# A change to a kernel

A Trainium2 kernel in Tile for eight cores. Each change is traced through the code before it is run; then its result is given, and at the end why.

## The reference

~~~python
import numpy as np
import jax
import jax.numpy as jnp
def _softmax(x, axis=-1):
    return jax.nn.softmax(x, axis=axis)
def _gelu(x):
    return jax.nn.gelu(x, approximate=True)
def _silu(x):
    return jax.nn.silu(x)
def _sigmoid(x):
    return jax.nn.sigmoid(x)
def _layernorm(x, axis=-1, eps=1e-05):
    m = jnp.mean(x, axis=axis, keepdims=True)
    v = jnp.var(x, axis=axis, keepdims=True)
    return (x - m) / jnp.sqrt(v + eps)
def _scatter_add(tgt, idx, src, axis=0):
    return tgt.at[idx].add(src)
def _segment_sum(src, seg, n):
    return jax.ops.segment_sum(src, seg, n)
kernel_name = 'mk_seq_preln_d1_jaxref_r2_728c2d'
def setup_float32(seed: int=0):
    np.random.seed(seed)
    _w = jnp.asarray
    def _L0_attn_setup():
        import jax, jax.numpy as jnp
        import numpy as np
        FP32_EPS = 1.1920929e-07
        def rms_norm(x):
            return x * jax.lax.rsqrt(jnp.mean(x * x, axis=-1, keepdims=True) + FP32_EPS)
        key = jax.random.key(0)
        k1, k2, k3, k4 = jax.random.split(key, 4)
        n_embd, n_qkv = (512, 512)
        B, T = (4, 4096)
        def casted_init(k, out_f, in_f):
            s = 3.0 ** 0.5 * in_f ** (-0.5)
            return jax.random.uniform(k, (out_f, in_f), jnp.float32, -s, s)
        return {'x': jax.random.normal(k1, (B, T, n_embd), jnp.float32), 'w_qkv': casted_init(k2, 3 * n_qkv, n_embd), 'w_swiglu': casted_init(k3, 2 * n_embd, n_qkv), 'w_out': casted_init(k4, n_embd, n_embd)}
    _L0_attn_in = _L0_attn_setup()
    def _L0_ffn_setup():
        import jax, jax.numpy as jnp
        import numpy as np
        E = 8
        K = 2
        B, S, H = (4, 1024, 512)
        key = jax.random.key(0)
        k1, k2, k3 = jax.random.split(key, 3)
        hidden_states = jax.random.normal(k1, (B, S, H), dtype=jnp.float32)
        weight = jax.random.normal(k2, (E, H, H), dtype=jnp.float32) * 0.02
        bias = jnp.zeros((E, H), dtype=jnp.float32)
        router_weight = jax.random.normal(k3, (E, H), dtype=jnp.float32) * 0.01
        router_bias = jnp.zeros((E,), dtype=jnp.float32)
        return {'hidden_states': hidden_states, 'weight': weight, 'bias': bias, 'router_weight': router_weight, 'router_bias': router_bias}
    _L0_ffn_in = _L0_ffn_setup()
    _d = {'L0_attn_x': _L0_attn_in['x'], 'L0_attn_w_qkv': _L0_attn_in['w_qkv'], 'L0_attn_w_swiglu': _L0_attn_in['w_swiglu'], 'L0_attn_w_out': _L0_attn_in['w_out'], 'L0_ffn_weight': _L0_ffn_in['weight'], 'L0_ffn_bias': _L0_ffn_in['bias'], 'L0_ffn_router_weight': _L0_ffn_in['router_weight'], 'L0_ffn_router_bias': _L0_ffn_in['router_bias']}
    _x0 = _d['L0_attn_x']
    _d['L0_attn_x'] = jax.random.normal(jax.random.fold_in(jax.random.key(0), 1), (8, 1024, 512), dtype=_x0.dtype)
    del _x0
    return _d
def reference_float32(L0_attn_x, L0_attn_w_qkv, L0_attn_w_swiglu, L0_attn_w_out, L0_ffn_weight, L0_ffn_bias, L0_ffn_router_weight, L0_ffn_router_bias):
    def _L0_attn_ref(x, w_qkv, w_swiglu, w_out):
        import jax, jax.numpy as jnp
        import numpy as np
        FP32_EPS = 1.1920929e-07
        def rms_norm(x):
            return x * jax.lax.rsqrt(jnp.mean(x * x, axis=-1, keepdims=True) + FP32_EPS)
        qkv = jnp.einsum('btd,ed->bte', rms_norm(x), w_qkv)
        q, k, v = jnp.split(qkv, 3, axis=-1)
        q = rms_norm(q)
        k = rms_norm(k)
        w = jnp.exp(k)
        kv = w * v
        w = jnp.cumsum(w, axis=1)
        kv = jnp.cumsum(kv, axis=1)
        y = kv / (w + 1e-06)
        y = jax.nn.sigmoid(q) * y
        uv = jnp.einsum('bte,fe->btf', y, w_swiglu)
        u, g = jnp.split(uv, 2, axis=-1)
        return x + jnp.einsum('btd,ed->bte', u * jax.nn.silu(g), w_out)
    def _L0_ffn_ref(hidden_states, weight, bias, router_weight, router_bias):
        import jax, jax.numpy as jnp
        import numpy as np
        E = 8
        K = 2
        B, S, H = (4, 1024, 512)
        b, s, h = hidden_states.shape
        flat = hidden_states.reshape(b * s, h)
        logits = flat @ router_weight.T + router_bias
        scores = jax.nn.softmax(logits, axis=-1)
        _, topk_idx = jax.lax.top_k(scores, K)
        y = jnp.einsum('th,ehk->tek', flat, weight) + bias[None]
        sel = jnp.take_along_axis(y, topk_idx[:, :, None], axis=1)
        out = sel.sum(axis=1).reshape(b, s, h)
        return out
    x = L0_attn_x
    x = x + _L0_attn_ref(_layernorm(x, axis=-1), L0_attn_w_qkv, L0_attn_w_swiglu, L0_attn_w_out)
    x = x + _L0_ffn_ref(_layernorm(x, axis=-1), L0_ffn_weight, L0_ffn_bias, L0_ffn_router_weight, L0_ffn_router_bias)
    return x
_drawn_inputs = setup_float32
def setup_float32(seed=0):
    import zlib
    import numpy as np
    out = dict(_drawn_inputs(seed))
    spreads = {'L0_ffn_bias': (0.0, 0.1), 'L0_ffn_router_bias': (0.0, 0.1)}
    factors = {'L0_attn_w_qkv': 2.906}
    for name, (base, spread) in spreads.items():
        noise = np.random.default_rng([zlib.crc32(name.encode()), seed]).standard_normal(out[name].shape)
        drawn = base * np.exp(spread * noise) if base else spread * noise
        out[name] = jnp.asarray(drawn.astype(out[name].dtype))
    for name, factor in factors.items():
        out[name] = (out[name] * factor).astype(out[name].dtype)
    return out
def setup_inputs():
    return {k: jnp.asarray(v).astype(jnp.bfloat16) for k, v in setup_float32(0).items()}
def reference(**inputs):
    out = reference_float32(**{k: v.astype(jnp.float32) for k, v in inputs.items()})
    return jax.tree.map(lambda v: v.astype(jnp.bfloat16), out)
~~~

## The kernel

This version passes the check below. Parts that the changes do not touch are left out, as marked.

~~~python
import numpy as np
import ml_dtypes
from concourse import bass, mybir
from contextlib import ExitStack
BF = mybir.dt.bfloat16
F32 = mybir.dt.float32
U32 = mybir.dt.uint32
ACT = mybir.ActivationFunctionType
ALU = mybir.AluOpType
ET = mybir.EngineType
D = 512
# ... lines 12 to 17 stand in the diff
LAT = 0.2
def input_shard_spec():
    return {"L0_attn_x": (("core_a", "core_b", "hbm"), None, None)}
class Plan:
    def __init__(self, caps):
        self.caps = caps
        self.ops = []
        self.last_w = {}
        self.readers = {}
        self.tag = {}
        self.users = {}
    def op(self, eng, dur, fn, r=(), w=(), alloc=(), prio=0.0, after=0.0):
        i = len(self.ops)
        deps = set()
        for key, tag in alloc:
            self.tag[key] = tag
        for k in r:
            deps.update(self.last_w.get(k, ()))
        for k in w:
            deps.update(self.last_w.get(k, ()))
            deps.update(self.readers.get(k, ()))
        for k in w:
            self.last_w[k] = [i]
            self.readers[k] = []
        for k in r:
            self.readers.setdefault(k, []).append(i)
        for k in set(r) | set(w):
            self.users[k] = self.users.get(k, 0) + 1
        deps.discard(i)
        self.ops.append(dict(eng=eng, dur=dur, fn=fn, deps=deps, keys=set(r) | set(w), alloc=[k for k, _ in alloc], prio=prio, after=after))
        return i
    def order(self):
        ops = self.ops
        n = len(ops)
        fin = [None] * n
        left = [len(o["deps"]) for o in ops]
        succ = [[] for _ in range(n)]
        for i, o in enumerate(ops):
            for d in o["deps"]:
                succ[d].append(i)
        free = {t: [0.0] * c for t, c in self.caps.items()}
        users = dict(self.users)
        lastuse = {}
        eng = {}
        ready = [i for i in range(n) if left[i] == 0]
        seq = []
        while ready:
            best = None
            for i in ready:
                o = ops[i]
                s = max(eng.get(o["eng"], 0.0), o["after"])
                for d in o["deps"]:
                    s = max(s, fin[d] + (LAT if ops[d]["eng"] != o["eng"] else 0.0))
                need = {}
                ok = True
                for k in o["alloc"]:
                    t = self.tag[k]
                    j = need.get(t, 0)
                    need[t] = j + 1
                    f = sorted(free[t])
                    if j >= len(f):
                        ok = False
                        break
                    s = max(s, f[j] + LAT)
                if not ok:
                    continue
# ... lines 84 to 90 stand in the diff
            e = s + o["dur"]
            fin[i] = e
            eng[o["eng"]] = e
            for k in o["alloc"]:
                f = free[self.tag[k]]
                f.remove(min(f))
            for k in o["keys"]:
                lastuse[k] = max(lastuse.get(k, 0.0), e)
                users[k] -= 1
                if users[k] == 0 and k in self.tag:
                    free[self.tag[k]].append(lastuse[k])
            seq.append((s, i))
            for j in succ[i]:
                left[j] -= 1
                if left[j] == 0:
                    ready.append(j)
        assert len(seq) == n
        return [i for _, i in sorted(seq, key=lambda z: z[0])]
def kernel(tc, ins, outs):
    nc = tc.nc
    x_d = ins["L0_attn_x"]
    wqkv_d = ins["L0_attn_w_qkv"]
    wsw_d = ins["L0_attn_w_swiglu"]
    wo_d = ins["L0_attn_w_out"]
    we_d = ins["L0_ffn_weight"]
    be_d = ins["L0_ffn_bias"]
    rw_d = ins["L0_ffn_router_weight"]
    rb_d = ins["L0_ffn_router_bias"]
    out = outs[0]
    p = np.arange(128)
    ident_np = np.eye(128, dtype=np.float32)
    tri_np = (p[:, None] <= p[None, :]).astype(np.float32)
    cst_np = np.concatenate([ident_np, tri_np, 1.0 - tri_np, np.ones((128, 128), np.float32)], axis=1).astype(ml_dtypes.bfloat16)
    sel_np = np.zeros((8, 8, 128), np.float32)
# ... lines 125 to 131 stand in the diff
        b = np.float32(np.asarray(e1).astype(ml_dtypes.bfloat16))
        rows.append(b)
        e1 = np.float32(e1 - b)
    eps_np = np.tile(np.array(rows, np.float32)[:, None], (1, 512)).astype(ml_dtypes.bfloat16)
    cst_d = nc.inline_tensor(cst_np)
# ... lines 137 to 144 stand in the diff
        sp = st.enter_context(tc.sbuf_pool(name="small", bufs=4))
# ... lines 146 to 174 stand in the diff
        xr = x_d[0].rearrange("(t p) d -> p t d", p=128)
        out_r = out[:, :, :].rearrange("r (t p) d -> t p r d", p=128)
# ... lines 177 to 197 stand in the diff
        def wt(key, shape, dt):
            tag = key[0]
            T[key] = wp.tile(shape, dt, name=tag, tag=tag, bufs=CAPS[tag])
            return T[key]
        def ps(key, shape, dt):
            tag = P.tag[key]
            T[key] = pp.tile(shape, dt, name=tag, tag=tag, bufs=CAPS[tag])
            return T[key]
        V, S, G, PE = nc.vector, nc.scalar, nc.gpsimd, nc.tensor
        def small(key, shape, dt=F32, bufs=4):
            T[key] = sp.tile(shape, dt, name=key[0], tag=key[0], bufs=bufs)
            return T[key]
        def cost(e, n, x=1.0):
            return {"A": 0.19 + n * 0.000833, "D": 0.075 + n * 0.00104 * x, "G": 0.12 + n * 0.0017 * x, "P": n * COL}[e]
        def transposes(key, src, rows=128):
            t = ps(key, [128, KC, rows], BF)
            idn = ident if rows == 128 else ident[0:rows, 0:rows]
            for k in range(KC):
                PE.transpose(t[:, k, :], src(k), idn)
        def wtrans(nm, src, rows, scale, eng, dst, sem, after, prio):
            key = ("trw", nm)
            idn = ident if rows == 128 else ident[0:rows, 0:rows]
            def tr():
# ... lines 221 to 236 stand in the diff
        def rsq_ops(o, i, tmp, eps, r, w, prio, n):
            P.op("D", 0.1, lambda: V.tensor_scalar(tmp(), i(), eps, None, ALU.add), r=r, w=[(w, "t")], prio=prio)
            P.op("G", 0.5 + 0.17 * n, lambda: G.tensor_tensor(o(), tmp(), mhalf[:, 0:n], ALU.pow), r=[(w, "t")], w=[w], prio=prio)
        def stats(t0, t1, after, prio):
            n = t1 - t0
            mv = cp.tile([128, n, 2], F32, name=f"mv{t0}")
            s = cp.tile([128, 7, n], F32, name=f"st{t0}")
            for t in range(t0, t1):
                def f(t=t):
                    bs = sp.tile([128, 6], F32, name="bs", tag="bs")
                    V.bn_stats(bs[:], x_sb[:, t, :])
                    V.bn_aggr(mv[:, t - t0, :], bs[:])
                P.op("D", 0.75, f, w=[("mv", t)], after=after, prio=prio)
            m, v = mv[:, :, 0], mv[:, :, 1]
            rstd, sc, nms, rp1, nmr, tmp, tmp2 = (s[:, i, :] for i in range(7))
            a, b = ("rstd", t0), ("rst2", t0)
            rsq_ops(lambda: rstd, lambda: v, lambda: tmp, LN_EPS, [("mv", t) for t in range(t0, t1)], a, prio, n)
            def f1():
                V.tensor_tensor(tmp2, rstd, rstd, ALU.mult)
                V.tensor_tensor(tmp2, tmp2, v, ALU.mult)
            P.op("D", 0.15, f1, r=[a], w=[("q", t0)], prio=prio)
            rsq_ops(lambda: tmp2, lambda: tmp2, lambda: tmp, RMS_EPS, [("q", t0)], b, prio, n)
            def f2():
                V.tensor_tensor(sc, tmp2, rstd, ALU.mult)
                V.scalar_tensor_tensor(nms, m, -1.0, sc, ALU.mult, ALU.mult)
                V.scalar_tensor_tensor(nmr, m, -1.0, rstd, ALU.mult, ALU.mult)
                V.tensor_scalar(rp1, rstd, 1.0, None, ALU.add)
            P.op("D", 0.3, f2, r=[a, b], w=[("stat", t) for t in range(t0, t1)], prio=prio)
            for t in range(t0, t1):
                C[t] = [z[:, t - t0:t - t0 + 1] for z in (sc, nms, rp1, nmr)]
        cc_box = []
# ... lines 268 to 291 stand in the diff
            def k(nm, *a):
                return (nm, t) + a
            def pr(o):
                return b0 + o
            P.op("G", 1.0, lambda: G.tensor_scalar(xall[:, t, :], x_sb[:, t, :], C[t][2], C[t][3], ALU.mult, ALU.add),
                 r=[("stat", t)], w=[k("x2")], prio=pr(5))
            P.op("D", 0.25, lambda: V.tensor_scalar(wt(k("xn"), [128, D], BF)[:], x_sb[:, t, :], C[t][0], C[t][1], ALU.mult, ALU.add),
                 r=[("stat", t)], w=[k("xn")], alloc=[(k("xn"), "xn")], prio=pr(-3))
            P.op("P", cost("P", 512), lambda: transposes(k("trx"), lambda c: T[k("xn")][:, c * 128:(c + 1) * 128]),
                 r=[k("xn")], w=[k("trx")], alloc=[(k("trx"), "tr")], prio=pr(-2))
            P.op("D", 0.35, lambda: V.tensor_copy(wt(k("xnT"), [128, KC, 128], BF)[:], T[k("trx")][:]),
                 r=[k("trx")], w=[k("xnT")], alloc=[(k("xnT"), "xnT")], prio=pr(-1.5))
            def proj(j):
                pq = ps(k("mm", j), [128, D], F32)
                for c in range(KC):
                    PE.matmul(pq[:].rearrange("p (r f) -> p r f", r=8), lhsT=T[k("xnT")][:, c, :], rhs=wqT[j][:, :, c, :], start=(c == 0), stop=(c == KC - 1))
            def square(j, col):
                junk = wp.tile([128, D], BF, name="junk", tag="junk", bufs=1)
                if j == 1:
                    small(k("ms"), [128, 2])
                S.activation(junk[:], T[k("mm", j)][:], ACT.Square, scale=float(D) ** -0.5, accum_out=T[k("ms")][:, col:col + 1])
            def rr():
                r_ = small(k("rr"), [128, 2])
                S.activation(r_[:], T[k("ms")][:], ACT.Ln, bias=bc[:, 0:1])
                S.activation(r_[:], r_[:], ACT.Exp, scale=-0.5)
            for i, j in enumerate((1, 0)):
                P.op("P", cost("P", 2048), lambda j=j: proj(j), r=[k("xnT")] + [("w", ("q", j))], w=[k("mm", j)],
                     alloc=[(k("mm", j), "mm")], prio=pr(i))
                P.op("A", cost("A", 512) + 0.1, lambda j=j: square(j, j), r=[k("mm", j)], w=[k("ms", j)], prio=pr(1 + i))
            P.op("A", 0.4, rr, r=[k("ms", 0), k("ms", 1)], w=[k("rr")], prio=pr(3))
            P.op("P", cost("P", 2048), lambda: proj(2), r=[k("xnT")] + [("w", ("q", 2))], w=[k("mm", 2)],
                 alloc=[(k("mm", 2), "mm")], prio=pr(2))
            P.op("A", cost("A", 512), lambda: S.activation(wt(k("w"), [128, D], BF)[:], T[k("mm", 1)][:], ACT.Exp, scale=T[k("rr")][:, 1:2]),
                 r=[k("rr"), k("mm", 1)], w=[k("w")], alloc=[(k("w"), "w")], prio=pr(3.5))
            P.op("A", cost("A", 512), lambda: S.activation(wt(k("eq"), [128, D], BF)[:], T[k("mm", 0)][:], ACT.Exp, scale=T[k("rr")][:, 0:1]),
                 r=[k("rr"), k("mm", 0)], w=[k("eq")], alloc=[(k("eq"), "eq")], prio=pr(4))
            P.op("D", cost("D", 512), lambda: V.tensor_tensor(wt(k("kv"), [128, D], BF)[:], T[k("w")][:], T[k("mm", 2)][:], ALU.mult),
                 r=[k("w"), k("mm", 2)], w=[k("kv")], alloc=[(k("kv"), "kv")], prio=pr(4))
            def csum(bank, m, src, first):
                if t == 0 and first:
                    if bank is cw:
                        PE.matmul(cw[:], lhsT=ones[0:3, :], rhs=epsr[:], start=True, stop=True, skip_group_check=True)
                    PE.matmul(bank[:], lhsT=m, rhs=src[:], start=(bank is ckv), stop=True, skip_group_check=True)
                else:
                    PE.matmul(bank[:], lhsT=m, rhs=src[:], start=False, stop=True, skip_group_check=True)
            P.op("P", cost("P", 512), lambda: csum(cw, tri, T[k("w")], True), r=[k("w")], w=["cw"], prio=pr(4.5))
            P.op("P", cost("P", 512), lambda: csum(ckv, tri, T[k("kv")], True), r=[k("kv")], w=["ckv"], prio=pr(5))
            P.op("D", cost("D", 512), lambda: V.scalar_tensor_tensor(wt(k("den"), [128, D], F32)[:], T[k("eq")][:], 1.0, cw[:], ALU.add, ALU.mult),
# ... lines 340 to 342 left out
            P.op("D", cost("D", 512), lambda: V.tensor_tensor(wt(k("y"), [128, D], BF)[:], ckv[:], T[k("den")][:], ALU.mult),
                 r=["ckv", k("den")], w=[k("y")], alloc=[(k("y"), "y")], prio=pr(7))
# ... lines 345 to 349 left out
            P.op("D", 0.35, lambda: V.tensor_copy(wt(k("yT"), [128, KC, 128], BF)[:], T[k("try")][:]),
                 r=[k("try")], w=[k("yT")], alloc=[(k("yT"), "yT")], prio=pr(8))
# ... lines 352 to 360 left out
            P.op("D", 0.35, lambda: V.tensor_scalar(T[k("eg")][:], T[k("eg")][:], 1e18, None, ALU.min), w=[k("eg")], prio=pr(10))
# ... lines 362 to 364 left out
            P.op("D", cost("D", 512), lambda: V.tensor_tensor(T[k("sg")][:], T[k("sg")][:], T[k("g")][:], ALU.mult), r=[k("g")], w=[k("sg")], prio=pr(11.5))
            P.op("D", cost("D", 512), lambda: V.tensor_tensor(wt(k("zT"), [128, KC, 128], BF)[:], T[k("sg")][:], T[k("u")][:], ALU.mult),
                 r=[k("u"), k("sg")], w=[k("zT")], alloc=[(k("zT"), "zT")], prio=pr(12))
            def attn():
                pa = ps(k("at"), [128, D], F32)
                for c in range(KC):
                    PE.matmul(pa[:].rearrange("p (r f) -> p r f", r=8), lhsT=T[k("zT")][:, c, :], rhs=woT[:, :, c, :], start=(c == 0), stop=(c == KC - 1))
            P.op("P", cost("P", 2048), attn, r=[k("zT")] + [("w", "o")], w=[k("at")], alloc=[(k("at"), "mm")], prio=pr(12.5))
            x2 = xall[:, t, :]
            def res2():
                V.tensor_tensor(x2, T[k("at")][:], x2, ALU.add)
            P.op("D", cost("D", 512), res2, r=[k("at")], w=[k("x2")], prio=pr(13))
            def bn():
                bs = sp.tile([128, 6], F32, name="bs", tag="bs")
                V.bn_stats(bs[:], x2)
                mv = small(k("mv2"), [128, 2])
                V.bn_aggr(mv[:], bs[:])
            P.op("D", 0.75, bn, r=[k("x2")], w=[k("mv2")], prio=pr(13.5))
            def rs_add():
                V.tensor_scalar(small(k("rt"), [128, 1])[:], T[k("mv2")][:, 1:2], LN_EPS, None, ALU.add)
            def rs_pow():
                G.tensor_tensor(small(k("rs"), [128, 1])[:], T[k("rt")][:], mhalf[:, 0:1], ALU.pow)
            P.op("D", 0.1, rs_add, r=[k("mv2")], w=[k("rt")], prio=pr(13.6))
            P.op("G", 0.7, rs_pow, r=[k("rt")], w=[k("rs")], prio=pr(13.8))
            P.op("D", 0.4, lambda: V.tensor_scalar(wt(k("h"), [128, D], F32)[:], x2, T[k("mv2")][:, 0:1], T[k("rs")][:], ALU.subtract, ALU.mult),
                 r=[k("x2"), k("rs")], w=[k("h")], alloc=[(k("h"), "h")], prio=pr(14))
            P.op("G", 0.6, lambda: G.tensor_copy(wt(k("hi"), [128, D], BF)[:], T[k("h")][:]), r=[k("h")], w=[k("hi")], alloc=[(k("hi"), "hi")], prio=pr(14.2))
            P.op("G", 0.85, lambda: G.tensor_tensor(wt(k("lo"), [128, D], BF)[:], T[k("h")][:], T[k("hi")][:], ALU.subtract),
                 r=[k("h"), k("hi")], w=[k("lo")], alloc=[(k("lo"), "lo")], prio=pr(14.4))
            for i, (nm, src) in enumerate((("hiT", "hi"), ("loT", "lo"))):
                P.op("P", cost("P", 512), lambda nm=nm, src=src: transposes(k("tr" + nm), lambda c: T[k(src)][:, c * 128:(c + 1) * 128]),
                     r=[k(src)], w=[k("tr" + nm)], alloc=[(k("tr" + nm), "tr")], prio=pr(14.6 + .4 * i))
                P.op("A", cost("A", 512), lambda nm=nm: S.copy(wt(k(nm), [128, KC, 128], BF)[:], T[k("tr" + nm)][:]),
                     r=[k("tr" + nm)], w=[k(nm)], alloc=[(k(nm), nm)], prio=pr(14.8 + .4 * i))
            def logits():
                pl = ps(k("pl"), [128, 8], F32)
                for nm, s0 in (("hiT", True), ("loT", False)):
                    for c in range(KC):
                        PE.matmul(pl[:], lhsT=T[k(nm)][:, c, :], rhs=rwT[:, c, :], start=(s0 and c == 0), stop=False)
                PE.matmul(pl[:], lhsT=ones[0:1, :], rhs=rb[:], start=False, stop=True)
            P.op("P", 0.5, logits, r=[k("hiT"), k("loT"), ("rw",)], w=[k("pl")], alloc=[(k("pl"), "tr")], prio=pr(15.5))
            def top():
                lg = small(k("lg"), [128, 8])
                V.tensor_copy(lg[:], T[k("pl")][:])
                mx = small(k("mx"), [128, 8])
                V.max(mx[:], lg[:])
                ix = small(k("ix"), [128, 8], U32)
# ... lines 412 to 427 stand in the diff
                    PE.matmul(pb[:, e, :], lhsT=sel[:, hf * 4 + e, :], rhs=T[k("mT")][:], start=True, stop=True)
            def mbc(hf):
# ... lines 430 to 439 stand in the diff
                    PE.matmul(po[:], lhsT=T[k("mT")][:], rhs=be[:], start=True, stop=False)
                po = T[k("po")]
                for c in range(KC):
                    PE.matmul(po[:], lhsT=T[k("hm", e)][:, c, :], rhs=we[:, e, c, :], start=False, stop=(e == NE - 1 and c == KC - 1))
            for e in range(NE):
                P.op("D", 0.35, lambda e=e: V.tensor_tensor(wt(k("hm", e), [128, KC, 128], BF)[:], T[k("hiT")][:], T[k("mb")][:, e:e + 1, :].broadcast_to([128, KC, 128]), ALU.mult),
                     r=[k("hiT"), k("mb")], w=[k("hm", e)], alloc=[(k("hm", e), "hm")], prio=pr(F + e * 2 - 2))
                P.op("P", cost("P", 2048 + (512 if e == 0 else 0)), lambda e=e: moe(e), r=[k("hm", e), k("mT")], w=[k("po")],
# ... lines 448 to 463 stand in the diff
~~~

## The check

Each version is built for the chip and then run in the instruction-level simulator with its race detector on. The run must end, and the outputs must be finite and agree with the reference within bounds. A version can fail by a data race, a semaphore race, a deadlock, NaN or inf, wrong values, a read of memory that it has not written, or a refusal by the build. The simulator fills memory that was never written with NaN and refuses most reads of bytes that still belong to an earlier tile. Tile gives a tile its slot at its first write; tiles of one tag take their slots in the order in which the code first writes them, while other ready work may be reordered; a deadlock over slots is found when the kernel is built.

## Change 1, to the kernel above

~~~diff
--- before.py
+++ after.py
@@ -12,6 +12,9 @@
 KC = 4
 NT = 8
 NE = 8
+NS = 6
+NJ = 2 * NS + 7
+CAP = NS * 128
 LN_EPS = 1e-5
 RMS_EPS = 1.1920929e-07
 COL = 0.000513
@@ -84,7 +87,7 @@
                 c = (max(s, eng.get(o["eng"], 0.0) + 0.12), o["prio"], i, s)
                 if best is None or c < best:
                     best = c
-            assert best is not None, "stuck"
+            assert best is not None, ("stuck", [(ops[i]["eng"], ops[i]["alloc"], sorted(ops[i]["keys"], key=str)[:4], ops[i]["prio"]) for i in ready][:20], {k: len(v) for k, v in free.items()})
             _, _, i, s = best
             o = ops[i]
             ready.remove(i)
@@ -125,7 +128,10 @@
     for e in range(8):
         sel_np[e, e, :] = 1.0
     sel_np = sel_np.reshape(8, 1024).astype(ml_dtypes.bfloat16)
-    iota_np = np.tile(np.arange(8, dtype=np.float32), (128, 1))
+    iota_np = np.zeros((128, 8 + 48 + NJ * 8), np.float32)
+    iota_np[:, 0:8] = np.arange(8)
+    iota_np[:, 8:8 + 8 * NS] = np.tile(np.arange(NS) * 128.0, 8)
+    iota_np[:, 56:] = np.repeat(np.arange(NJ), 8)
     e1 = np.float32(1e-6)
     rows = []
     for _ in range(3):
@@ -137,8 +143,8 @@
     sel_d = nc.inline_tensor(sel_np)
     eps_d = nc.inline_tensor(eps_np)
     iota_d = nc.inline_tensor(iota_np)
-    CAPS = dict(tr=2, mm=3, po=1, xn=1, xnT=2, junk=1, w=2, eq=2, kv=2, den=2, y=2, yT=2, eg=2, sg=2, zT=2, h=1, hi=2, lo=1,
-                hiT=3, loT=2, mb=2, hm=4, ot=2)
+    CAPS = dict(tr=2, mm=3, po=1, X=5, XT=2, Y=3, Y1=2, mk=2, xn=1, xnT=2, junk=1, w=2, eq=2, kv=2, den=1, y=2, yT=2, eg=1, sg=1, zT=2, h=1, hi=3, lo=1,
+                hiT=3, loT=2, mb=1, hm=3, ot=2)
     with ExitStack() as st:
         cp = st.enter_context(tc.sbuf_pool(name="const", bufs=1))
         wp = st.enter_context(tc.sbuf_pool(name="work", bufs=1))
@@ -146,29 +152,35 @@
         pp = st.enter_context(tc.psum_pool(name="ps", bufs=1))
         cst = cp.tile([128, 512], BF, name="cst")
         sel = cp.tile([8, 8, 128], BF, name="sel")
-        iota = cp.tile([128, 8], F32, name="iota")
+        iota_t = cp.tile([128, 56 + NJ * 8], F32, name="iota")
+        iota = iota_t[:, 0:8]
+        kst = iota_t[:, 8:8 + 8 * NS].rearrange("p (e k) -> p e k", e=8)
+        jst = iota_t[0:1, 56:].rearrange("p (j e) -> p j e", e=8)
         ident, tri, ctri, ones = (cst[:, i * 128:(i + 1) * 128] for i in range(4))
         x_sb = cp.tile([128, NT, D], BF, name="x_sb")
         xall = cp.tile([128, NT, D], F32, name="xall")
         epsr = cp.tile([3, D], BF, name="epsr")
         bc = cp.tile([128, 3], F32, name="bc")
+        cst32 = cp.tile([128, 8], F32, name="cst32")
         mhalf = cp.tile([128, 8], F32, name="mhalf")
         every = [cp.tile([128, 8, D], BF, name=f"ev{t}") for t in range(NT)]
         we = cp.tile([128, NE, KC, D], BF, name="we")
         be = cp.tile([8, D], BF, name="be")
-        rw_n = cp.tile([8, D], BF, name="rw_n")
+        rw_n = wp.tile([128, D], BF, name="rw_n", tag="Y1", bufs=CAPS["Y1"])
         rb = cp.tile([1, 8], BF, name="rb")
         wqT = [cp.tile([128, 8, KC, 64], BF, name=f"wqT{j}") for j in range(3)]
         wswT = cp.tile([128, 8, KC, 128], BF, name="wswT")
         woT = cp.tile([128, 8, KC, 64], BF, name="woT")
-        wq_n = cp.tile([64, 3, D], BF, name="wq_n")
-        wsw_n = cp.tile([128, D], BF, name="wsw_n")
-        wo_n = cp.tile([64, D], BF, name="wo_n")
+        dp = st.enter_context(tc.tile_pool(name="dr", bufs=1, space=bass.MemoryType.DRAM))
+        Xs = dp.tile([8 * CAP + 7 * 128, D], BF, name="Xs")
+        Ys = dp.tile([NJ * 128, D], BF, name="Ys")
+        keep = {}
+        for t in range(NS):
+            keep["m0", t] = cp.tile([128, 8], F32, name=f"m0_{t}")
+            keep["m1", t] = cp.tile([128, 8], F32, name=f"m1_{t}")
+            keep["r", t] = cp.tile([128, 2], F32, name=f"r_{t}")
+        nreg = cp.tile([1, 2 * NJ], mybir.dt.int32, name="nreg")
         mine = {}
-        for j in range(3):
-            mine["q", j] = cp.tile([128, KC, 64], BF, name=f"mq{j}")
-        mine["sw"] = cp.tile([128, KC, 128], BF, name="msw")
-        mine["o"] = cp.tile([128, KC, 64], BF, name="mo")
         rwT = cp.tile([128, KC, 8], BF, name="rwT")
         cw = pp.tile([128, D], F32, name="cw")
         ckv = pp.tile([128, D], F32, name="ckv")
@@ -177,21 +189,31 @@
         pid = nc.sync.partition_id()
         nc.scalar.preload_act_table_set("natural_log_exp_and_others")
         nc.sync.dma_start(out=cst[:], in_=cst_d[:, :])
-        nc.sync.dma_start(out=wq_n[:], in_=wqkv_d[:, :].rearrange("(j q) d -> q j d", j=3)[bass.ds(pid * 64, 64)])
-        nc.sync.dma_start(out=x_sb[:, 0:1], in_=xr[:, 0:1])
+        wq_s = wqkv_d[:, :].rearrange("(j q) d -> q j d", j=3)[bass.ds(pid * 64, 64)]
+        wq_n = []
+        for j in (1, 0, 2):
+            wq_n.append(wp.tile([128, D], BF, name=f"wq_n{j}", tag="X", bufs=CAPS["X"]))
+        wq_n = [wq_n[1], wq_n[0], wq_n[2]]
+        wsw_n = wp.tile([128, D], BF, name="wsw_n", tag="X", bufs=CAPS["X"])
+        wo_n = wp.tile([128, D], BF, name="wo_n", tag="X", bufs=CAPS["X"])
+        for j in (1, 0, 2):
+            nc.sync.dma_start(out=wq_n[j][0:64, :], in_=wq_s[:, j])
+            if j == 1:
+                nc.sync.dma_start(out=x_sb[:, 0:1], in_=xr[:, 0:1])
         nc.sync.dma_start(out=wsw_n[:], in_=wsw_d[bass.ds(pid * 128, 128), :])
-        nc.sync.dma_start(out=wo_n[:], in_=wo_d[bass.ds(pid * 64, 64), :])
+        nc.sync.dma_start(out=wo_n[0:64, :], in_=wo_d[bass.ds(pid * 64, 64), :])
         nc.sync.dma_start(out=x_sb[:, 1:2], in_=xr[:, 1:2])
         nc.sync.dma_start(out=x_sb[:, 2:4], in_=xr[:, 2:4])
         nc.sync.dma_start(out=epsr[:], in_=eps_d[:, :])
-        nc.sync.dma_start(out=rw_n[:], in_=rw_d[:, :])
-        nc.sync.dma_start(out=iota[:], in_=iota_d[:, :])
+        nc.sync.dma_start(out=rw_n[0:8, :], in_=rw_d[:, :])
+        nc.sync.dma_start(out=iota_t[:], in_=iota_d[:, :])
         nc.sync.dma_start(out=sel[:], in_=sel_d[:, :].rearrange("k (e p) -> k e p", e=8))
         nc.sync.dma_start(out=be[:], in_=be_d[:, :])
         nc.sync.dma_start(out=rb[:], in_=rb_d[:].rearrange("(o e) -> o e", o=1))
         for i, b in enumerate((RMS_EPS, 20.0 * 0.6931471805599453 * -1.0, 1.0)):
             nc.vector.memset(bc[:, i:i + 1], b)
         nc.vector.memset(mhalf[:], -0.5)
+        nc.vector.memset(cst32[:], 1.0)
         P = Plan(CAPS)
         T = {}
         C = {}
@@ -221,16 +243,19 @@
                 t = ps(key, [128, KC, rows], BF)
                 for k in range(KC):
                     PE.transpose(t[:, k, :], src(k), idn)
-            P.op("P", 0.5, tr, w=[key], alloc=[(key, "tr")], after=after, prio=prio)
+            mtag = "Y" if nm[0] == "q" else "XT"
+            P.op("L", 0.0, lambda: None, w=[("stg", nm)], alloc=[(("stg", nm), "X")], prio=-9)
+            P.op("P", 0.5, tr, r=[("stg", nm)], w=[key], alloc=[(key, "tr")], after=after, prio=prio)
             def evac():
+                mine[nm] = wp.tile([128, D], BF, name="mine", tag=mtag, bufs=CAPS[mtag])[:, 0:KC * rows].rearrange("p (c f) -> p c f", c=KC)
                 if eng == "D":
-                    V.tensor_scalar(mine[nm][:], T[key][:], scale, None, ALU.mult)
+                    V.tensor_scalar(mine[nm], T[key][:], scale, None, ALU.mult)
                 else:
-                    S.mul(mine[nm][:], T[key][:], scale)
-            P.op(eng, 0.4, evac, r=[key], w=[("mine", nm)], prio=prio)
+                    S.mul(mine[nm], T[key][:], scale)
+            P.op(eng, 0.4, evac, r=[key, ("stg", nm)], w=[("mine", nm)], alloc=[(("mine", nm), mtag)], prio=prio)
             def send():
                 cc = cc_box[0]
-                cc.remote_dma_broadcast_einops(dst[:], mine[nm][:], remote_sem=cc.sems[sem], repeat="R p c f -> S p R c f")
+                cc.remote_dma_broadcast_einops(dst[:], mine[nm], remote_sem=cc.sems[sem], repeat="R p c f -> S p R c f")
                 cc.wait_inc(cc.sems[sem], 16, acquire=[dst[:]])
             P.op("G", 0.4, send, r=[("mine", nm)], w=[("wsent", nm)], prio=prio)
             P.op("X" + str(nm), 3.5, lambda: None, r=[("wsent", nm)], w=[("w", nm)], prio=prio)
@@ -268,24 +293,163 @@
         shared = [w[:] for w in wqT] + [wswT[:], woT[:]] + [e[:] for e in every]
         cc_box.append(st.enter_context(tc.collective(replica_groups=[list(range(8))], shared_outs=shared, sems=5 + NT)))
         for i, j in enumerate((1, 0, 2)):
-            wtrans(("q", j), lambda k, j=j: wq_n[:, j, k * 128:(k + 1) * 128], 64, -1.0 if j == 0 else 1.0, "ADA"[i], wqT[j], j, 3.5, 0 + .1 * i)
+            wtrans(("q", j), lambda k, j=j: wq_n[j][0:64, k * 128:(k + 1) * 128], 64, -1.0 if j == 0 else 1.0, "ADA"[i], wqT[j], j, 3.5, 0 + .1 * i)
         stats(0, 1, 3.5, 1)
         wtrans("sw", lambda k: wsw_n[:, k * 128:(k + 1) * 128], 128, 1.0, "D", wswT, 3, 4.5, 2)
-        wtrans("o", lambda k: wo_n[:, k * 128:(k + 1) * 128], 64, 1.0, "A", woT, 4, 4.5, 2.5)
+        wtrans("o", lambda k: wo_n[0:64, k * 128:(k + 1) * 128], 64, 1.0, "A", woT, 4, 4.5, 2.5)
         stats(1, 2, 5.5, 5)
         stats(2, 4, 6.5, 10)
         for j in range(5):
             def ld(j=j):
                 if j == 0:
                     G.dma_start(out=x_sb[:, 4:8], in_=xr[:, 4:8])
+                    nz = 8 * CAP // 128 + 7
+                    z = wp.tile([128, D], BF, name="zero", tag="ot", bufs=CAPS["ot"])
+                    G.memset(z[:], 0.0)
+                    G.dma_start(out=Xs[:, :].rearrange("(n p) d -> p n d", p=128), in_=z[:].unsqueeze(1).broadcast_to([128, nz, D]))
                 else:
                     G.dma_start(out=we[:, 2 * j - 2:2 * j], in_=we_d[2 * j - 2:2 * j].rearrange("e (k p) n -> p e k n", p=128))
             P.op("G", 0.5, ld, r=[("wsent", "o")], w=[("ld", j)], prio=3 + .1 * j)
         stats(4, 8, 18, 40)
-        P.op("P", 0.15, lambda: transposes(("trw", "rw"), lambda k: rw_n[:, k * 128:(k + 1) * 128], 8), w=[("trw", "rw")], alloc=[(("trw", "rw"), "tr")], after=15, prio=18)
+        P.op("P", 0.15, lambda: transposes(("trw", "rw"), lambda k: rw_n[0:8, k * 128:(k + 1) * 128], 8), w=[("trw", "rw")], alloc=[(("trw", "rw"), "tr")], after=15, prio=18)
         P.op("D", 0.15, lambda: V.tensor_copy(rwT[:], T["trw", "rw"][:]), r=[("trw", "rw")], w=[("rw",)], prio=18)
-        STEP = 16.0
-        FSTEP = 18.0
+        STEP = 10.0
+        msum = [cp.tile([128, 8], BF, name=f"msum{i}") for i in range(2)]
+        def sparse_ops(t, k, pr):
+            def rank():
+                rk = ps(k("rk"), [128, 8], F32)
+                PE.matmul(rk[:], lhsT=tri, rhs=T[k("mk")][:], start=True, stop=(t == 0))
+                if t > 0:
+                    PE.matmul(rk[:], lhsT=ones, rhs=msum[(t - 1) % 2][:], start=False, stop=True)
+            P.op("P", 0.15, rank, r=[k("mk"), ("msum", t - 1)], w=[k("rk")], alloc=[(k("rk"), "tr")], prio=pr(16.2))
+            def msum_up():
+                if t == 0:
+                    V.tensor_copy(msum[0][:], T[k("mk")][:])
+                else:
+                    V.tensor_tensor(msum[t % 2][:], msum[(t - 1) % 2][:], T[k("mk")][:], ALU.add)
+            P.op("D", 0.1, msum_up, r=[k("mk"), ("msum", t - 1)], w=[("msum", t)], prio=pr(16.2))
+            def slots():
+                r = keep["r", t]
+                si = small(k("si"), [128, 2], U32)
+                for i, m in enumerate(("m0", "m1")):
+                    jk = small(("jk", t, i), [128, 8])
+                    V.scalar_tensor_tensor(jk[:], T[k("rk")][:], -1.0, keep[m, t][:], ALU.add, ALU.mult, accum_out=r[:, i:i + 1])
+                V.scalar_tensor_tensor(si[:], T[k("ixf")][:], float(CAP), r[:], ALU.mult, ALU.add)
+            P.op("D", 0.5, slots, r=[k("rk")], w=[k("si")], prio=pr(16.3))
+            for i in range(2):
+                def scat(i=i):
+                    ins_ = G.indirect_dma_start(out=Xs[:, :], out_offset=bass.IndirectOffsetOnAxis(ap=T[k("si")][:, i:i + 1], axis=0),
+                                                in_=T[k("hi")][:], in_offset=None)
+                    for o in scats:
+                        tc.declare_no_dep(ins_.ins if hasattr(ins_, "ins") else ins_, o, reason="the rows of two scatters are disjoint")
+                    scats.append(ins_.ins if hasattr(ins_, "ins") else ins_)
+                P.op("G", 1.4, scat, r=[k("si"), k("hi")], w=[("scat", t, i)], prio=pr(16.5))
+        scats = []
+        def dispatch_ops():
+            pr0 = 110.0
+            if True:
+                def counts():
+                    t = ps(("cnt",), [128, 8], F32)
+                    PE.matmul(t[:], lhsT=ones, rhs=msum[(NS - 1) % 2][:], start=True, stop=True)
+                P.op("P", 0.1, counts, r=[("msum", NS - 1)], w=[("cnt",)], alloc=[(("cnt",), "tr")], prio=0)
+            T["nt"] = cp.tile([128, 8], F32, name="nt")
+            T["sx"] = cp.tile([128, 8], F32, name="sx")
+            T["si_"] = cp.tile([128, 8], F32, name="si_")
+            big = cp.tile([128, 8 * NS], F32, name="big")
+            cmp_ = cp.tile([1, NJ, 8], F32, name="cmp_")
+            cm2 = cp.tile([1, NJ, 8], F32, name="cm2")
+            ej = cp.tile([1, 4, NJ], F32, name="ej")
+            def calc():
+                b3 = big[:].rearrange("p (e k) -> p e k", e=8)
+                cnt = small(("cntS", 0), [128, 8])
+                V.tensor_copy(cnt[:], T["cnt",][:])
+                V.tensor_tensor(b3, cnt[:].unsqueeze(2).broadcast_to([128, 8, NS]), kst, ALU.is_gt)
+                V.tensor_reduce(T["nt"][:], b3, mybir.AxisListType.X, ALU.add)
+                V.tensor_tensor_scan(T["si_"][:], cst32[:], T["nt"][:], 0.0, ALU.mult, ALU.add)
+                V.tensor_tensor(T["sx"][:], T["si_"][:], T["nt"][:], ALU.subtract)
+                V.tensor_tensor(cmp_[:], T["si_"][0:1, :].unsqueeze(1).broadcast_to([1, NJ, 8]), jst, ALU.is_le)
+                V.tensor_tensor(cm2[:], cmp_[:], T["nt"][0:1, :].unsqueeze(1).broadcast_to([1, NJ, 8]), ALU.mult)
+                V.tensor_reduce(ej[:, 0, :], cmp_[:], mybir.AxisListType.X, ALU.add)
+                V.tensor_reduce(ej[:, 1, :], cm2[:], mybir.AxisListType.X, ALU.add)
+                V.tensor_tensor(ej[:, 2, :], jst[:, :, 0], ej[:, 1, :], ALU.subtract)
+                V.tensor_scalar(ej[:, 3, :], ej[:, 0, :], float(NS), None, ALU.mult)
+                V.tensor_tensor(ej[:, 2, :], ej[:, 2, :], ej[:, 3, :], ALU.add)
+                V.tensor_scalar(nreg[:, 0:NJ], ej[:, 2, :], 128.0, None, ALU.mult)
+                V.tensor_scalar(nreg[:, NJ:], ej[:, 0, :], 7.0, None, ALU.min)
+            P.op("D", 1.9, calc, r=[("cnt",)], w=[("nreg",)], prio=0)
+            for t in range(NS):
+                def gidx(t=t):
+                    gi = small(("gi", t), [128, 2], U32, bufs=NS)
+                    g = small(("gf", t), [128, 2])
+                    for i, m in enumerate(("m0", "m1")):
+                        jk = small(("jk", t, i + 2), [128, 8])
+                        V.scalar_tensor_tensor(jk[:], T["sx"][:], 128.0, keep[m, t][:], ALU.mult, ALU.mult, accum_out=g[:, i:i + 1])
+                    V.tensor_tensor(gi[:], g[:], keep["r", t][:], ALU.add)
+                P.op("D", 0.5, gidx, r=[("nreg",), ("si", t)], w=[("gi", t)], prio=120)
+            allsc = [("scat", t, i) for t in range(NS) for i in range(2)]
+            for j in range(NJ):
+                X, XT, Y = ("X", j), ("XT", j), ("Y", j)
+                def ldx(j=j):
+                    T["X", j] = wp.tile([128, D], BF, name="X", tag="X", bufs=CAPS["X"])
+                    row = nc.sync.value_load(nreg[0:1, j:j + 1], min_val=0, max_val=8 * CAP + 6 * 128)
+                    nc.sync.dma_start(out=T["X", j][:], in_=Xs[bass.ds(row, 128), :])
+                P.op("SP", 0.4, ldx, r=[("nreg",)] + allsc, w=[("Xi", j)], alloc=[(X, "X")], prio=pr0 + j)
+                P.op("Q", 0.5, lambda: None, r=[("Xi", j)], w=[("Xq", j)], prio=pr0 + j)
+                P.op("X", 0.0, lambda: None, r=[("Xq", j)], w=[X], prio=pr0 + j)
+                def trx(j=j):
+                    transposes(("trX", j), lambda c: T["X", j][:, c * 128:(c + 1) * 128])
+                P.op("P", cost("P", 512), trx, r=[X], w=[("trX", j)], alloc=[(("trX", j), "tr")], prio=pr0 + j)
+                e1, e2 = ("A", "D") if j % 2 else ("D", "A")
+                def ev1(j=j, e1=e1):
+                    o = T["XT", j] = wp.tile([128, KC, 128], BF, name="XT", tag="XT", bufs=CAPS["XT"])
+                    (V.tensor_copy if e1 == "D" else S.copy)(o[:], T["trX", j][:])
+                P.op(e1, cost(e1, 512) * (1 if e1 == "A" else .6), ev1, r=[("trX", j)], w=[XT], alloc=[(XT, "XT")], prio=pr0 + j)
+                def mmj(j=j):
+                    er = PE.value_load(nreg[0:1, NJ + j:NJ + j + 1], min_val=0, max_val=7)
+                    po = ps(("pj", j), [128, D], F32)
+                    for c in range(KC):
+                        PE.matmul(po[:], lhsT=T["XT", j][:, c, :], rhs=we[:, bass.ds(er, 1), c, :].rearrange("p o n -> p (o n)"), start=(c == 0), stop=(c == KC - 1))
+                P.op("P", cost("P", 2048) + 0.3, mmj, r=[XT, ("nreg",)], w=[("pj", j)], alloc=[(("pj", j), "mm")], prio=pr0 + j)
+                def ev2(j=j, e2=e2):
+                    o = T["Y", j] = wp.tile([128, D], BF, name="Y", tag="Y", bufs=CAPS["Y"])
+                    (V.tensor_copy if e2 == "D" else S.copy)(o[:], T["pj", j][:])
+                P.op(e2, cost(e2, 512), ev2, r=[("pj", j)], w=[Y], alloc=[(Y, "Y")], prio=pr0 + j)
+                P.op("SP", 0.1, lambda j=j: nc.sync.dma_start(out=Ys[j * 128:(j + 1) * 128, :], in_=T["Y", j][:]), r=[Y], w=[("Ys", j)], prio=pr0 + j)
+                P.op("Z%d" % j, 2.0, lambda: None, r=[("Ys", j)], w=[("Yd", j)], prio=pr0 + j)
+            for t in range(NS):
+                def k(nm, *a, t=t):
+                    return (nm, t) + a
+                pf = 140 + 3 * t
+                x2 = xall[:, t, :]
+                def bias(k=k):
+                    po = ps(k("pbi"), [128, D], F32)
+                    PE.matmul(po[:], lhsT=T[k("mT")][:], rhs=be[:], start=True, stop=True)
+                P.op("P", cost("P", 512), bias, r=[k("mT")], w=[k("pbi")], alloc=[(k("pbi"), "mm")], prio=pf - 40)
+                P.op("D", cost("D", 512), lambda k=k, x2=x2: V.tensor_tensor(x2, T[k("pbi")][:], x2, ALU.add), r=[k("pbi")], w=[k("x2")], prio=pf - 40)
+                for i in range(2):
+                    def gat(t=t, i=i, k=k):
+                        if i == 0:
+                            d = x_sb[:, t, :]
+                        else:
+                            d = wt(k("Y1"), [128, D], BF)[:]
+                        G.indirect_dma_start(out=d, out_offset=None, in_=Ys[:, :], in_offset=bass.IndirectOffsetOnAxis(ap=T["gi", t][:, i:i + 1], axis=0))
+                    P.op("G", 1.5, gat, r=[("gi", t)] + [("Yd", j) for j in range(NJ)], w=[k("gt", i)], alloc=[(k("Y1"), "Y1")] if i else (), prio=pf)
+                    P.op("W%d" % i, 2.0, lambda: None, r=[k("gt", i)], w=[k("gd", i)], prio=pf)
+                P.op("D", cost("D", 512), lambda t=t, x2=x2: V.tensor_tensor(x2, x2, x_sb[:, t, :], ALU.add), r=[k("gd", 0)], w=[k("x2")], prio=pf)
+                def fin(k=k, x2=x2):
+                    V.tensor_tensor(wt(k("ot"), [128, D], BF)[:], x2, T[k("Y1")][:], ALU.add)
+                P.op("D", cost("D", 512), fin, r=[k("gd", 1), k("x2"), k("Y1")], w=[k("ot")], alloc=[(k("ot"), "ot")], prio=pf)
+                send_ops(t, pf)
+        def send_ops(t, prio):
+            def send():
+                cc = cc_box[0]
+                ot = T["ot", t]
+                cc.remote_dma_broadcast_einops(every[t][:], ot[:], remote_sem=cc.sems[5 + t], repeat="R p f -> S p R f")
+                cc.wait_inc(cc.sems[5 + t], 16, acquire=[every[t][:]])
+            P.op("G", 0.4, send, r=[("ot", t)], w=[("sent", t)], prio=prio)
+            P.op("Q", 3.0, lambda: None, r=[("sent", t)], w=[("arr", t)], prio=prio)
+            P.op("SP", 0.1, lambda: nc.sync.dma_start(out=out_r[t], in_=every[t][:]), r=[("arr", t)], w=[("sto", t)], prio=prio)
+            P.op("Q", 3.2, lambda: None, r=[("sto", t)], w=[("sto2", t)], prio=prio)
         def tile_ops(t):
             b0 = 12.0 + t * STEP
             last = t == NT - 1
@@ -412,16 +576,22 @@
                 V.max_index(ix[:], mx[:], lg[:])
                 ixf = small(k("ixf"), [128, 2])
                 V.tensor_copy(ixf[:], ix[:, 0:2])
-                m0 = small(k("m0"), [128, 8])
-                V.tensor_scalar(m0[:], iota[:], ixf[:, 0:1], None, ALU.is_equal)
-                mk = small(k("mk"), [128, 8], BF)
-                V.scalar_tensor_tensor(mk[:], iota[:], ixf[:, 1:2], m0[:], ALU.is_equal, ALU.add)
-            P.op("D", 0.7, top, r=[k("pl")], w=[k("mk")], prio=pr(16))
+                m0 = keep["m0", t] if t < NS else small(k("m0"), [128, 8])
+                V.tensor_scalar(m0[:], iota, ixf[:, 0:1], None, ALU.is_equal)
+                mk = wp.tile([128, 8], BF, name="mk", tag="mk", bufs=2)
+                T[k("mk")] = mk
+                if t < NS:
+                    m1 = keep["m1", t]
+                    V.tensor_scalar(m1[:], iota, ixf[:, 1:2], None, ALU.is_equal)
+                    V.tensor_tensor(mk[:], m0[:], m1[:], ALU.add)
+                else:
+                    V.scalar_tensor_tensor(mk[:], iota, ixf[:, 1:2], m0[:], ALU.is_equal, ALU.add)
+            P.op("D", 0.7, top, r=[k("pl")], w=[k("mk")], alloc=[(k("mk"), "mk")], prio=pr(16))
             def maskT():
                 pm = ps(k("pm"), [8, 128], BF)
                 PE.transpose(pm[:], T[k("mk")][:], ident)
             P.op("P", 0.1, maskT, r=[k("mk")], w=[k("pm")], alloc=[(k("pm"), "tr")], prio=pr(16.2))
-            P.op("D", 0.15, lambda: V.tensor_copy(small(k("mT"), [8, 128], BF)[:], T[k("pm")][:]), r=[k("pm")], w=[k("mT")], prio=pr(16.4))
+            P.op("D", 0.15, lambda: V.tensor_copy(small(k("mT"), [8, 128], BF, bufs=NS + 1)[:], T[k("pm")][:]), r=[k("pm")], w=[k("mT")], prio=pr(16.4))
             def pbc(hf):
                 pb = ps(k("pb", hf), [128, 4, 128], F32)
                 for e in range(4):
@@ -430,10 +600,13 @@
                 if hf == 0:
                     wt(k("mb"), [128, 8, 128], BF)
                 S.copy(T[k("mb")][:, hf * 4:hf * 4 + 4, :], T[k("pb", hf)][:])
+            if t < NS:
+                sparse_ops(t, k, pr)
+                return
             for hf in range(2):
                 P.op("P", cost("P", 512), lambda hf=hf: pbc(hf), r=[k("mT")], w=[k("pb", hf)], alloc=[(k("pb", hf), "mm")], prio=pr(16.6 + hf * .2))
                 P.op("A", cost("A", 512), lambda hf=hf: mbc(hf), r=[k("pb", hf)], w=[k("mb")], alloc=[(k("mb"), "mb")] if hf == 0 else (), prio=pr(16.8 + hf * .2))
-            F = 19.0 + t * (FSTEP - STEP)
+            F = 100.0
             def moe(e):
                 if e == 0:
                     po = ps(k("po"), [128, D], F32)
@@ -448,16 +621,12 @@
                      alloc=[(k("po"), "po")] if e == 0 else (), prio=pr(F + e * 2), after=30.0)
             P.op("D", cost("D", 512), lambda: V.tensor_tensor(wt(k("ot"), [128, D], BF)[:], T[k("po")][:], x2, ALU.add),
                  r=[k("po"), k("x2")], w=[k("ot")], alloc=[(k("ot"), "ot")], prio=pr(F + 17))
-            def send():
-                cc = cc_box[0]
-                ot = T[k("ot")]
-                cc.remote_dma_broadcast_einops(every[t][:], ot[:], remote_sem=cc.sems[5 + t], repeat="R p f -> S p R f")
-                cc.wait_inc(cc.sems[5 + t], 16, acquire=[every[t][:]])
-                nc.sync.dma_start(out=out_r[t], in_=every[t][:])
-            P.op("G", 0.4, send, r=[k("ot")], w=[k("sent")], prio=pr(F + 18))
+            send_ops(t, pr(F + 18))
         for t in range(NT):
             tile_ops(t)
+            if t == NS - 1:
+                dispatch_ops()
         order = P.order()
-        st.enter_context(tc.manual_schedule(engines={ET.PE, ET.Activation, ET.DVE, ET.Pool}))
+        st.enter_context(tc.manual_schedule(engines={ET.PE, ET.Activation, ET.DVE, ET.Pool, ET.SP}))
         for i in order:
             P.ops[i]["fn"]()
~~~

### Trace

1. Hunks in order.
 - Constants `NS = 6`, `NJ = 19`, `CAP = 768`; a longer "stuck" message; `iota_np` widened to 208 columns.
 - `CAPS` gains X=5, XT=2, Y=3, Y1=2, mk=2 and alters den, eg, sg, hi, mb, hm.
 - Weight staging and `mine` move onto those tags; DRAM tiles `Xs`, `Ys`; `keep`, `nreg`, `cst32`.
 - Loads are redirected; `wtrans` gains a staging key; `Xs` is zeroed; `STEP` becomes 10.
 - New `sparse_ops`, `dispatch_ops`, `send_ops`; `top` splits its mask; mT gets 7 slots; tiles 0 to 5 leave the dense path; SP joins the manual schedule.

2. Constants. Columns are 8 + 48 + 152 = 208, and `iota_t` has 56 + 19*8 = 208. `kst` is read as (e k), filled with `np.tile(np.arange(NS)*128, 8)`: k varies fastest. `jst` is (j e), filled by `np.repeat`: e varies fastest. Both agree.

3. Staging. The first writes on tag X are `wq_n[1]`, `wq_n[0]`, `wq_n[2]`, wsw, wo: five tiles, five slots, created in that order too. Does `("X", 0)` come too early? The plan allocates `("stg", nm)` on X and frees it after `evac`, which reads that key, so the first `ldx` follows a transpose. `rw_n` on Y1 is written in rows 0:8 and read as `rw_n[0:8, ...]`. `wq_n[j][0:64]` and `wo_n[0:64]` match their 64-row loads. The three q copies of `mine` take Y's three slots, sw and o take XT's two; the view `[:, 0:KC*rows]` is 256 or 512 columns, all written by `evac`.

4. Space. Removed: staging, `mine`, old iota, about 9.2 KB, plus den 2 KB, mb 2 KB, hm 1 KB, and one eg and one sg whose dtypes are left out. Added: 12 KB of X to Y1 tags, hi 1 KB, iota 0.8 KB, mT 0.75 KB and small tiles, about 18 KB. Growth is between nothing and 2 KB; the total cannot be formed. PSUM: tr 2 + mm 3 + po 1 + cw + ckv = 8 banks, unchanged, and `rk`, `cnt`, `pj`, `pbi` use existing tags.

5. Ranks. `rk` is `tri` times mk, opened with `start=True`, plus `ones` times `msum[(t-1)%2]`. At t=0 it is one matmul with stop; at t=3 it reads msum[0], holding tiles 0 to 2; at t=5 again msum[0], tiles 0 to 4. Values up to 6 are exact in bf16. Can `msum_up(t)` overwrite `msum[t%2]` before `rank(t-1)` is issued? No plan key forbids it. But `msum_up(t)` needs `top(t)`, a whole tile chain after `top(t-1)`, while `rank(t-1)` is ready at once with priority 16.2 and only needs a tr slot. The inversion needs a delay of about one tile step, which is unlikely. Once issued in that order, Tile orders the write after the read.

6. Slots. `slots` sums (rk - 1)*mask into r, then si = ixf*768 + r. The rank counts both choices, so the 1536 rows are distinct, each below 8*768 = 6144. Both operands of each instruction include at most one PSUM tensor (`rk`), as the Trainium skill's PSUM page demands. How `accum_out` combines is taken as a sum; the Trainium skill does not give this builder call.

7. The tile table. nt counts the thresholds 0, 128, ..., 640 exceeded, which is ceil(n/128). The scan gives inclusive sums. Sum of nt lies between 12 and 19. For j below the total, e counts `si_ <= j`, and the row is (j - sx[e] + 6e)*128. For unused j=18 with total 12: (18 - 12 + 48)*128 = 6912, equal to max_val 8*768 + 768; the read ends at 7040, the height of `Xs`. Expert index 8 is cut to 7 by `ALU.min`. All 19 blocks of `Ys` are written.

8. Unwritten rows of `Xs`. The zero tile covers 55*128 = 7040 rows, on G, in `ld(0)`. It has no plan key to the scatters, but is priority 3 and near the start, while a scatter needs logits of tile 0. Later rows hold zeros, so no NaN reaches a matmul.

9. Scatters. `declare_no_dep` is called here between scatters only. Rows are disjoint by step 6, so the bytes do not conflict. Does `ldx` still wait for all twelve? The plan lists `allsc`, which fixes the code's order only, and the DMA page says that DMAs through one engine are not ordered. The question is whether Tile keeps every scatter as a writer of `Xs` after the declaration. The printed code does not show the tracker, so this stays the main open risk.

10. Expert matmuls. `mmj` loads the index into a PE register and reads `we[:, bass.ds(er, 1), c, :]` as 512 columns; output is one fp32 bank. lhsT is X transposed by c, as the dense path does with hiT. No row scaling is needed because weights are 0/1 selections. `be` through mT adds bias for both choices.

11. Gather. gi = sx*128 + r, so rank 130 of an expert lands in its second block: correct. It is written U32, and `keep["r", t]` has its own tile per t. Gather 0 overwrites `x_sb[:, t, :]`, whose last readers are stats, xn and the G residual; Tile makes the write follow them. The `x2` adds are chained by `k("x2")`, and h is registered as a reader earlier, so bias cannot enter the normalisation.

12. mT slots: eight tiles, seven slots, not in the plan. mT(7) needs the last reader of one earlier mT, such as `bias(0)`, issued first or reachable. `bias(0)` is ready from about tile 0's end with priority 100, and needs only PE and one mm slot. Between attn(7) and mT(7) lies h, hi, lo, two transposes and logits, with little mm demand, so the earliest-start choice takes `bias(0)` there at the latest. A cycle would need PE starved throughout that stretch. The si tag has four slots, read by scatters of four tiles back: already issued.

13. SP order. `sto` waits on arrivals from the same linear program on other cores; every wait points to an earlier position, so in-order SP closes no cycle. hi=3 is held until its scatter in the plan (`r=[k("si"), k("hi")]`), and Tile holds it until the DMA ends. `("Y1", t)` is allocated by gather 1 and freed by `fin`.

14. Weighing. Indices, shapes and values close. Open are tracking of unordered scatters (race), exact space, and the two unmodelled orders of steps 5 and 12, each improbable. The riskiest new access is `in_=Xs[bass.ds(row, 128), :]`; its bounds close by `max_val=8 * CAP + 6 * 128`, its contents by the zero DMA and the scatters. The forecast is a pass, with a race as the likeliest alternative.

Verdict before the run: it passes the check (chance of passing: 66 in 100).

### Result

The version passed the check.

## Why change 1 passed

A near version produced NaN or inf:

~~~text
concourse.bass_interp.WorkerFailure: Worker process crashed during simulation: 1 (exit code 1), 2 (exit code 1), 3 (exit code 1), 4 (exit code 1), 5 (exit code 1), 6 (exit code 1), 7 (exit code 1), 8 (exit code 1)
Worker 1 raised bass_rust.NonfiniteError: Xs_138 has 8192 nan elements, 12.5%
(The other workers' errors are in this exception's `raised`, and on stderr.)
~~~

From that version to this one:

~~~diff
--- before.py
+++ after.py
@@ -304,4 +304,8 @@
                 if j == 0:
                     G.dma_start(out=x_sb[:, 4:8], in_=xr[:, 4:8])
+                    nz = 8 * CAP // 128 + 7
+                    z = wp.tile([128, D], BF, name="zero", tag="ot", bufs=CAPS["ot"])
+                    G.memset(z[:], 0.0)
+                    G.dma_start(out=Xs[:, :].rearrange("(n p) d -> p n d", p=128), in_=z[:].unsqueeze(1).broadcast_to([128, nz, D]))
                 else:
                     G.dma_start(out=we[:, 2 * j - 2:2 * j], in_=we_d[2 * j - 2:2 * j].rearrange("e (k p) n -> p e k n", p=128))
~~~

The weak place is the tail of each expert's region in `Xs`. The scatters write 6·128·2 = 1536 rows, while `ldx` always loads whole blocks of 128 rows through `Xs[bass.ds(row, 128), :]`. An expert whose count is not a multiple of 128 leaves its last block partly unscattered, and unused blocks get no scattered row at all.

What keeps this right is in `ld(0)`: `G.memset(z[:], 0.0)`, then one DMA that broadcasts `z` over nz = 48 + 7 = 55 blocks, which is 7040 rows, the full height of `Xs`. It stands in the code's order before every scatter. Its plan priority is 3, and a scatter needs tile 0's logits first.

The near version lacks exactly these four lines. Its message gives 8192 NaN elements as 12.5%, so 65536 elements were checked: 128·512, one block. 8192/512 is 16 whole rows, so the likely read is an `ldx` of a block with 112 scattered rows and 16 that nothing wrote.

The rule that decides it is the check's statement that never-written memory holds NaN, together with the message. By the code, `gi` names only ranked rows, so the padding rows of `Ys` are not gathered; what they would do on a chip was not run.

The trace in hindsight. Step 8 decided it: it names the unwritten rows of `Xs` and closes them with the zero DMA over 55·128 = 7040 rows. Step 7 supplies the bound, 6912 + 128 = 7040.

The result settles, for the simulated run, the doubts left open: the tracking of the scatters after `declare_no_dep` (step 9), the space (step 4), and the orders of steps 5 and 12. Step 9 rested on unseen builder behaviour, step 6 on a guess that `accum_out` sums, step 4 on sizes of `eg` and `sg` in left-out lines, and steps 5 and 12 on likelihood in the planned order. No second fault was named.

To carry over. When a dense path is replaced by scattering rows into a padded buffer that is read in whole blocks, check that something writes every padding row, partial tails and unused blocks included, before the first block load.
